# A change to a kernel

A Trainium2 kernel in raw Bass. Each change is traced through the code before it is run; then its result is given, and at the end why.

## The inputs

From the reference program:

~~~python
kernel_name = 'mk_metaformer_d2_conv_nchw96_09e4d5'
~~~

The reference program's inputs, by name, type and shape:

~~~text
x: float32 [2, 96, 256, 256]
L0_conv_qkv_w: float32 [288, 96]
L0_conv_qkv_b: float32 [288]
L0_conv_proj_w: float32 [96, 96]
L0_conv_proj_b: float32 [96]
L0_conv_rel_height: float32 [23, 16]
L0_conv_rel_width: float32 [23, 16]
L0_ffn_W1: float32 [384, 96]
L0_ffn_b1: float32 [384]
L0_ffn_W2: float32 [96, 384]
L0_ffn_b2: float32 [96]
L1_conv_f_w: float32 [96, 96]
L1_conv_f_b: float32 [96]
L1_conv_v_w: float32 [96, 96]
L1_conv_v_b: float32 [96]
L1_conv_proj_w: float32 [96, 96]
L1_conv_proj_b: float32 [96]
L1_conv_sim_alpha: float32 [1]
L1_conv_sim_beta: float32 [1]
L1_ffn_W1: float32 [384, 96]
L1_ffn_b1: float32 [384]
L1_ffn_W2: float32 [96, 384]
L1_ffn_b2: float32 [96]
~~~

## The kernel

This version passes the check below. Parts that the changes do not touch are left out, as marked.

~~~python
from collections import namedtuple
from contextlib import ExitStack
import numpy as np
import concourse.bass as bass
from concourse import mybir
ALU = mybir.AluOpType
ACT = mybir.ActivationFunctionType
AX = mybir.AxisListType
F32 = mybir.dt.float32
I32 = mybir.dt.int32
F16 = mybir.dt.float16
F8 = mybir.dt.float8e5
BATCH, C, SIDE = 2, 96, 256
# ... lines 14 to 16 left out
WS, HALO = 8, 2
# ... lines 18 to 35 left out
NK = HID // 128
# ... lines 37 to 44 left out
N = QUADS * STRIPS
LAG_B = STRIPS + 2
LAG_C = 2 * STRIPS + 2
# ... lines 48 to 51 left out
        self.sem, self.count, self.lag = sem, count, lag
    def at(self, step, k):
        return step * self.count + (k + 1 - self.lag * self.count)
On = namedtuple("On", "ahead b1 b2 b c1 c2 c3 next_b next_c1 x2 reused")
def stage(n):
    return On(ahead=n + 1 < N, b1=n >= 1, b2=n >= 2, b=LAG_B <= n < LAG_B + N,
              c1=LAG_C <= n < LAG_C + N, c2=LAG_C < n <= LAG_C + N, c3=LAG_C + 1 < n <= LAG_C + N + 1,
              next_b=LAG_B <= n + 1 < LAG_B + N, next_c1=LAG_C <= n + 1 < LAG_C + N,
              x2=n + 2 < N, reused=n > LAG_B)
def build(nc, x, tok, consts, out, x2_kept, xn2_kept, sims_kept, top_xn, top_keys):
    with ExitStack() as ctx:
        def sb(name, shape, dt=F32):
            return ctx.enter_context(nc.sbuf_tensor(name, shape, dt))
        def signal(name, count, lag=0):
            return Signal(ctx.enter_context(nc.semaphore(name)), count, lag)
        def semaphore(name):
            return ctx.enter_context(nc.semaphore(name))
# ... lines 69 to 87 left out
        ident8 = sb("ident8", [128, 128], F8)
# ... lines 89 to 102 left out
        z8 = sb("z8", [128, TILES, C], F8)
        z8t = sb("z8t", [C, 2, 512], F8)
# ... lines 105 to 186 left out
        bank = [ctx.enter_context(nc.psum_tensor(f"bank{i}", [128, 512], F32)) for i in range(2)]
# ... lines 188 to 191 left out
        flipped = ctx.enter_context(nc.psum_tensor("flipped", [128, 2, 512], F32))
        hidden_bank = [flipped[:, i, :] for i in range(2)]
        pv = ctx.enter_context(nc.psum_tensor("pv", [128, 512], F32))
        misc = ctx.enter_context(nc.psum_tensor("misc", [128, 512], F32))
# ... lines 196 to 223 left out
        exp_ready = signal("exp_ready", 2 * TILES)
# ... lines 225 to 239 left out
        fill = [flipped[:, e, :] for e in range(2)]
# ... lines 241 to 246 left out
        zt_ready = signal("zt_ready", 2)
        h_ready = signal("h_ready", 2 * NK)
        h_evac = signal("h_evac", 2 * NK)
# ... lines 250 to 257 left out
        ft_ready = signal("ft_ready", 2, LAG_B)
# ... lines 259 to 308 left out
        def _(sp):
            def load(dst, name, done=const_loaded):
                sp.dma_start(dst, consts[name]).then_inc(done, 16)
# ... lines 312 to 431 left out
            def strip(n, par, on, column=0):
# ... lines 433 to 441 left out
                if on.c1:
# ... lines 443 to 447 left out
                if on.b1:
                    store_x2(n - 1)
                if on.ahead:
# ... lines 451 to 453 left out
            def drain(n, par, on):
                if on.c3:
                    store_out(n, par)
                if on.c1:
# ... lines 458 to 512 left out
            sp.wait_ge(x2_stored, N * 16)
            sp.wait_ge(simw_stored, N * 16 + 16)
        @block.tensor
        def _(pe):
            mm = nc.tensor.matmul
            def setup():
                for sig in (mean_ready, var_ready, rstd_spread, k_ready, v_ready, q_ready, s_ready,
                            flip_ready, pv_ready, heads_flip, proj_ready, pool_ready, zt_flip, h_ready,
                            y_ready, ft_flip, feat_ready, gather_ready, st_flip, mix_ready, zct_flip,
                            hc_ready, yc_ready, centre_pe, agg_pe):
                    pe.sem_inc(sig.sem, 1)
                pe.wait_ge(const_loaded, 16 * n_const)
                for i in range(n_wq):
                    if i >= 2:
                        pe.wait_ge(wq_stored, i - 1)
                    mm(work[i % 2][0:PROW, :], wqx[:, :], wq_m[:, i * 512:(i + 1) * 512],
                       start=True, stop=True).then_inc(wq_psum, 1)
                pe.wait_ge(wq_stored, n_wq)
                pe.wait_ge(setup_dve, 1)
            def mean(n, c):
                if c == 0:
                    pe.wait_ge(x_loaded, n * 32 + 96)
                if c >= 2:
                    pe.wait_ge(centred.sem, centred.at(n, c - 1))
# ... lines 537 to 544 stand in the diff
                    last = mm(misc[0:VT, t:t + 1], squares[c][:, j * VT:(j + 1) * VT],
                              mean_w[:, 0:1], start=True, stop=True)
                last.then_inc(var_ready.sem, 1)
            def spread(n, c):
                if c == 0:
                    pe.wait_ge(rstd_x.sem, rstd_x.at(n, 1))
                    if not isinstance(n, int) or n > 0:
                        pe.wait_ge(v_stored.sem, v_stored.at(n, 0))
                if c < 2:
                    pe.wait_ge(centred.sem, centred.at(n, 3))
                else:
                    pe.wait_ge(normed.sem, normed.at(n, c - 1))
                for j in range(4):
                    t = 4 * c + j
                    last = nc.tensor.transpose(work[spread_bank[c]][0:C, j * VT:(j + 1) * VT],
                                               rs_x[0:VT, t:t + 1].to_broadcast([VT, C]), ident[0:VT, 0:VT])
                last.then_inc(rstd_spread.sem, 1)
            def make_keys(n, c):
                if c == 0:
                    pe.wait_ge(normed.sem, normed.at(n, 3))
                if c < 2:
                    if not isinstance(n, int) or n > 0:
                        pe.wait_ge(s_shifted.sem, s_shifted.at(n, 0))
                else:
                    pe.wait_ge(k_stored.sem, k_stored.at(n, c - 1))
                mm(score[c % 2][0:C, 0:CH], wk[0:PROW, :], xn_new[0:PROW, c * CH:(c + 1) * CH],
                   start=True, stop=True).then_inc(k_ready.sem, 1)
            def make_queries(n, i, on=None):
# ... lines 573 to 580 left out
                dst = work[i % 2][:, :].rearrange("p (w y x) -> p w y x", y=WS, x=WS)
                rows = xn[0:PROW, HALO:HALO + WS, HALO:HALO + QS_].rearrange(
                    "p y (w r x) -> p r y w x", r=2, x=WS)[:, p]
                for j in range(WS):
                    for e in range(2):
                        mm(dst[64 * e:64 * e + 32, :, :, j], wq[0:PROW, p * WS + j, 2 * g + e, :],
                           xt[0:PROW, p, j, :, :], start=True, stop=True,
                           skip_group_check=True, tile_position=(0, 64 * e))
                        last = mm(dst[64 * e + 32:64 * e + 64, :, j, :], wq[0:PROW, 2 * WS + j, 2 * g + e, :],
# ... lines 590 to 592 left out
            def make_main(n, i, dst):
                pe.wait_ge(win_ready.sem, win_ready.at(n, i + 1))
                for j in range(4):
                    last = mm(dst[0][:, j * C:(j + 1) * C], win_xn[:, 4 * i + j, 0:MAIN],
                              wv[0:PROW, :], start=True, stop=True)
                last.then_inc(v_ready.sem, 1)
            def make_rest(n, i, dst):
                pe.wait_ge(rest_ready.sem, rest_ready.at(n, i + 1))
                for j in range(4):
                    last = mm(dst[1][0:C, j * C:(j + 1) * C], win_rest[:, i % 2, j, :],
                              wv[0:PROW, :], start=True, stop=True)
                last.then_inc(v_ready.sem, 1)
            def make_values(n, i, dst):
                make_main(n, i, dst)
                make_rest(n, i, dst)
            def attend(n, k, on):
                ahead, b1, b2 = on.ahead, on.b1, on.b2
                def scores(p):
# ... lines 611 to 617 left out
                    for g in range(NG):
                        for e in range(2):
                            for j in range(2):
                                w = 2 * p + j
                                last = mm(score[e][64 * j:64 * j + 64, g * NKEY:(g + 1) * NKEY],
# ... lines 623 to 627 left out
                def flip(p, e):
# ... lines 629 to 631 left out
                    else:
                        pe.wait_ge(exp_ready.sem, exp_ready.at(n, 2 * p - 1 + e))
                    if on.c3 and p == 1:
                        pe.wait_ge(yc_evac.sem, yc_evac.at(n, 1 + e))
                    if b1 and p in (2, 3, 4):
                        pe.wait_ge(h_evac.sem, h_evac.at(n - 1, 2 * p - 3 + e))
                    if b1 and p == 5:
# ... lines 639 to 649 left out
                def weigh(p):
# ... lines 651 to 659 left out
                    pe.wait_ge(exp_ready.sem, exp_ready.at(n, 2 * p + 2))
                    at = (p % 4) * NH * VC
                    for part in range(4):
                        tok_ = slice(32 * part, 32 * part + 32)
                        mm(pv[tok_, at:at + NH * VC], probs[0:C, p % 2, NH, tok_],
                           vrest[:, 2 * p + part // 2, :, :].rearrange("p i d -> p (i d)"),
                           start=True, stop=False, skip_group_check=True, tile_position=(0, 32 * part))
                    for i in range(NH):
                        for part in range(4):
                            tok_ = slice(32 * part, 32 * part + 32)
                            last = mm(pv[tok_, at + i * VC:at + (i + 1) * VC],
# ... lines 671 to 674 left out
                def flip_heads(b):
                    pe.wait_ge(heads_ready.sem, heads_ready.at(n, b + 1))
                    if b == 0:
                        if ahead:
                            pe.wait_ge(newton_x.sem, newton_x.at(n + 1, 1))
                        if b1:
                            pe.wait_ge(zt_ready.sem, zt_ready.at(n - 1, 2))
                        if on.b:
                            pe.wait_ge(ft_ready.sem, ft_ready.at(n, 2))
                        if on.c1:
# ... lines 685 to 688 left out
                    for j in range(4):
                        last = nc.tensor.transpose(misc[0:C, j * 128:(j + 1) * 128],
                                                   heads_out[:, j, :, :].rearrange("p i d -> p (i d)"),
                                                   ident[:, :])
                    last.then_inc(heads_flip.sem, 1)
                def project(b):
                    pe.wait_ge(heads_t_ready.sem, heads_t_ready.at(n, b + 1))
                    for j in range(4):
                        last = mm(misc[:, j * C:(j + 1) * C], heads_t[0:PROW, j * 128:(j + 1) * 128],
                                  wp[0:PROW, :], start=True, stop=True)
                    last.then_inc(proj_ready.sem, 1)
                scores(0)
                if b1:
                    flip_z(n - 1, 0)
                make_values(n, 0, work)
                for p in range(TILES):
                    if p + 1 < TILES:
                        scores(p + 1)
                    if p == 0:
                        if on.c3:
                            pe.wait_ge(hc_evac.sem, hc_evac.at(n - 1, 6))
                        if on.c2:
                            pe.wait_ge(mixed.sem, mixed.at(n - 1, 2))
                        make_values(n, 1, fill)
                    if p == 0 and ahead:
                        pe.wait_ge(v_stored.sem, v_stored.at(n, 2))
# ... lines 715 to 724 stand in the diff
                                pe.wait_ge(centred.sem, centred.at(n + 1, 3 - u))
                            pe.wait_ge(v_stored.sem, v_stored.at(n, 4))
                            features(n, u)
                    if p == 3 and ahead:
                        variance(n + 1, 2, on)
                    if p == 4:
                        pe.wait_ge(v_stored.sem, v_stored.at(n, 4))
                        if ahead:
                            pe.wait_ge(centred.sem, centred.at(n + 1, 3))
                        if on.c2:
                            pe.wait_ge(zct_ready.sem, zct_ready.at(n, 2))
                        elif on.b:
                            pe.wait_ge(fsq_ready.sem, fsq_ready.at(n, 2))
                            pe.wait_ge(dots_ready.sem, dots_ready.at(n, 2))
                        make_values(n, 2, work)
                    if p == 5:
                        pe.wait_ge(v_stored.sem, v_stored.at(n, 6))
                        make_values(n, 3, work)
                    if p == 6:
                        flip_heads(0)
                        if ahead:
                            spread(n + 1, 0)
                            spread(n + 1, 1)
                    if p == 7:
                        if ahead:
                            spread(n + 1, 2)
                        project(0)
                    flip(p, 0)
                    flip(p, 1)
                    if p >= 1:
                        weigh(p - 1)
                    if p == 0:
                        if ahead:
                            mean(n + 1, 1)
                        if on.c3:
                            pe.wait_ge(exp_ready.sem, exp_ready.at(n, 2))
                            output_c(n, 0)
                            output_c(n, 1)
                    if p == 1 and on.b:
# ... lines 764 to 769 stand in the diff
                    if p == 3 and on.c2:
                        pe.wait_ge(fsq_ready.sem, fsq_ready.at(n, 2))
                        pe.wait_ge(dots_ready.sem, dots_ready.at(n, 2))
                        flip_zc(n, 0)
                        flip_zc(n, 1)
                    if p == 4 and on.c1:
                        if ahead:
                            pe.wait_ge(newton_x.sem, newton_x.at(n + 1, 1))
                        flip_sims(n, on)
                    if p == 5:
                        if b2:
# ... lines 781 to 787 stand in the diff
                    if b1 and p == 4:
# ... lines 789 to 801 stand in the diff
                    make_keys(n + 1, 2)
                    make_queries(n + 1, 1)
                if on.c1:
                    if on.c2:
                        pe.wait_ge(hc_evac.sem, hc_evac.at(n, 5))
                    mix(n, 0, fill)
                if ahead:
                    make_queries(n + 1, 2)
                flip_heads(1)
                if ahead:
                    make_queries(n + 1, 3)
                if on.c1:
                    if on.c2:
                        pe.wait_ge(hc_evac.sem, hc_evac.at(n, 6))
                    mix(n, 1, fill)
                project(1)
                if ahead:
                    make_queries(n + 1, 4)
                    make_queries(n + 1, 5)
                if on.b:
                    pe.wait_ge(heads_ready.sem, heads_ready.at(n, 2))
                    gather(n, k % 2)
            def flip_z(f, u):
                pe.wait_ge(z_ready.sem, z_ready.at(f, u + 1))
                if u == 0:
                    pe.wait_ge(x1_ready.sem, x1_ready.at(f, 2))
# ... lines 828 to 841 stand in the diff
                    pe.wait_ge(h_evac.sem, h_evac.at(f, 0))
                pe.sem_inc(gate, 1)
                mm(hidden_bank[i % 2], w1q[0][:, k * 128:(k + 1) * 128], z8t[:, u, :],
                   start=True, stop=True).then_inc(h_ready.sem, 1)
            def output(f, u):
                pe.wait_ge(h_quant.sem, h_quant.at(f, NK * (u + 1)))
                pe.wait_ge(y_evac.sem, y_evac.at(f, 0))
                pe.wait_ge(h_evac.sem, h_evac.at(f, 2 * NK))
                pe.sem_inc(gate, 1)
                for j in range(4):
                    for k in range(NK):
                        last = mm(fill[u][:, j * C:(j + 1) * C],
                                  h8[:, k, u, j * 128:(j + 1) * 128], w2q[0][:, k, :],
                                  start=(k == 0), stop=(k == NK - 1))
                last.then_inc(y_ready.sem, 1)
            def pool(n, at=SUMS):
                pe.wait_ge(xn2_summed.sem, xn2_summed.at(n, 2))
                for u in range(2):
                    last = mm(pv[0:PROW, at + u:at + u + 1], xn2_sum[:, u, :], pool_w[:, :],
                              start=True, stop=True, skip_group_check=True)
                last.then_inc(pool_ready.sem, 1)
            def flip_features(n, u, par):
                if u == 0:
                    pe.wait_ge(b_loaded, (n - LAG_B) * 16 + 16)
                else:
                    pe.wait_ge(ft_ready.sem, ft_ready.at(n, 1))
                for j in range(4):
                    last = nc.tensor.transpose(misc[0:PROW, j * 128:(j + 1) * 128],
                                               xn2b[par][:, 4 * u + j, :], ident[:, :])
                last.then_inc(ft_flip.sem, 1)
            def features(n, u):
                pe.wait_ge(ft_ready.sem, ft_ready.at(n, u + 1))
                for j in range(4):
                    last = mm(work[u][:, j * (C + EM):(j + 1) * (C + EM)], xn2_t[:, 4 * u + j, :],
                              wfa[:, :], start=True, stop=True)
                last.then_inc(feat_ready.sem, 1)
            def gather(n, par):
                pe.wait_ge(simw_ready.sem, simw_ready.at(n, 1))
                pe.wait_ge(gather_added.sem, gather_added.at(n, 0))
                for u in range(2):
                    for j in range(4):
                        t = 4 * u + j
                        last = mm(pv[SW * j:SW * j + SW, GATHERED:GATHERED + PROW], simw[:, t, :],
# ... lines 885 to 887 left out
            def flip_sims(n, on):
                pe.wait_ge(simw_loaded, (n - LAG_C) * 16 + 16)
                if on.b:
                    pe.wait_ge(ft_ready.sem, ft_ready.at(n, 2))
                for u in range(2):
                    last = nc.tensor.transpose(misc[:, u * 128:(u + 1) * 128],
# ... lines 894 to 896 left out
            def mix(n, u, dst):
                pe.wait_ge(st_ready.sem, st_ready.at(n, 1))
                mm(dst[u][:, 0:4 * C], simw_t[:, u, :], mix_w[:, :, :].rearrange("p t c -> p (t c)"),
                   start=True, stop=True).then_inc(mix_ready.sem, 1)
            def flip_zc(n, u):
                pe.wait_ge(zc_ready.sem, zc_ready.at(n, u + 1))
                pe.sem_inc(gate, 1)
                for j in range(4):
                    last = mm(work[u][0:C, j * 128:(j + 1) * 128], z8c[:, 4 * u + j, :], ident8[:, :],
                              start=True, stop=True)
                last.then_inc(zct_flip.sem, 1)
            def hidden_c(n, i):
                u, k = i // NK, i % NK
                if k == 0:
                    pe.wait_ge(zct_ready.sem, zct_ready.at(n, u + 1))
                pe.wait_ge(hc_evac.sem, hc_evac.at(n, max(i - 1, 0)))
                pe.sem_inc(gate, 1)
                mm(hidden_bank[i % 2], w1q[1][:, k * 128:(k + 1) * 128], z8ct[:, u, :],
                   start=True, stop=True).then_inc(hc_ready.sem, 1)
            def output_c(n, u):
                pe.wait_ge(hc_quant.sem, hc_quant.at(n - 1, NK * (u + 1)))
                pe.sem_inc(gate, 1)
                for j in range(4):
                    for k in range(NK):
                        last = mm(fill[u][:, j * C:(j + 1) * C],
                                  h8c[:, k, u, j * 128:(j + 1) * 128], w2q[1][:, k, :],
                                  start=(k == 0), stop=(k == NK - 1))
                last.then_inc(yc_ready.sem, 1)
            def strip(n, k, on):
                attend(n, k, on)
                if not on.ahead:
                    pe.wait_ge(hc_evac.sem, hc_evac.at(n, 6))
                    pe.wait_ge(mixed.sem, mixed.at(n, 2))
                    flip_z(n, 0)
                    flip_z(n, 1)
                    for i in range(2 * NK):
                        hidden(n, i)
                    output(n, 0)
                    output(n, 1)
                    pe.wait_ge(gather_added.sem, gather_added.at(n, 1))
                    pool(n - 1)
                    pool(n, SUMS + 2)
            def drain(n, k, on):
                if on.c3:
                    pe.wait_ge(hc_evac.sem, hc_evac.at(n, 0))
                    pe.wait_ge(y_evac.sem, y_evac.at(N, 0))
                    output_c(n, 0)
                    output_c(n, 1)
                if on.b:
                    pe.wait_ge(st_ready.sem, st_ready.at(n, 0))
                    pe.wait_ge(zt_ready.sem, zt_ready.at(N, 0))
                    flip_features(n, 0, k % 2)
                    flip_features(n, 1, k % 2)
                if on.c2:
                    pe.wait_ge(mixed.sem, mixed.at(n, 0))
                    flip_zc(n, 0)
                    flip_zc(n, 1)
                    if on.c3:
                        pe.wait_ge(yc_evac.sem, yc_evac.at(n, 2))
                    for i in range(NK):
                        hidden_c(n, i)
                if on.c1:
# ... lines 959 to 969 left out
                if on.c1:
                    if on.c2:
                        pe.wait_ge(zct_ready.sem, zct_ready.at(n, 2))
                    mix(n, 0, work)
                    mix(n, 1, work)
                if on.b:
                    gather(n, k % 2)
            def edge(r, n, centres, mixing, on):
# ... lines 978 to 980 left out
                if on.ahead:
# ... lines 982 to 986 left out
                if centres:
                    mm(misc[0:C, 0:M1], wft[:, :], pooled[:, :, :].rearrange("p a b -> p (a b)"),
                       start=True, stop=True).then_inc(centre_pe.sem, 1)
                if mixing:
                    pe.wait_ge(gather_added.sem, gather_added.at(n - 1, 1))
                    mm(work[0][0:PROW, 256:256 + EM], sums_em[:, :], sel16[:, :], start=True, stop=True
                       ).then_inc(agg_pe.sem, 1)
                    pe.wait_ge(agg_dve.sem, agg_dve.at(r, 1))
                    mm(work[0][0:C, 0:EM], wvt1[:, :], flat, start=True, stop=True)
                    mm(work[0][0:C, 32:32 + EM], sel96[:, :], flat, start=True, stop=True
                       ).then_inc(agg_pe.sem, 1)
                if centres:
                    pe.wait_ge(centre_dve.sem, centre_dve.at(r, 3))
                    mm(misc[0:C, 8:8 + M1], block24[:, :], centre_sq[:, :],
                       start=True, stop=True).then_inc(centre_pe.sem, 1)
                if mixing:
                    pe.wait_ge(agg_dve.sem, agg_dve.at(r, 4))
                    for j in range(4):
                        last = mm(work[0][SW * j:SW * j + EM, 64:64 + C],
# ... lines 1006 to 1008 left out
                if centres:
                    pe.wait_ge(centre_dve.sem, centre_dve.at(r, 6))
                    mm(misc[0:PROW, 16:16 + EM], wfe[:, :], centre_b[:, :, :].rearrange("p e m -> p (e m)"),
# ... lines 1012 to 1019 left out
            for n in (-2, -1, 0):
# ... lines 1021 to 1028 left out
                for c in range(3):
                    make_keys(n, c)
# ... lines 1031 to 1054 left out
        def _(act):
            run = nc.scalar.activation
            def setup():
                for sig in (squared, k_stored, v_stored, q_stored, exp_ready, heads_t_ready, zt_ready,
                            h_evac, h_quant, y_evac, ft_ready, fsq_ready, exp_n_ready, st_ready,
                            zct_ready, hc_evac, hc_quant, yc_evac):
                    act.sem_inc(sig.sem, 1)
                for i in range(n_wq):
                    act.wait_ge(wq_psum, i + 1)
                    run(wq_flat[0:PROW, i * 512:(i + 1) * 512], work[i % 2][0:PROW, :], ACT.Copy,
                        scale=float(DH) ** -0.5).then_inc(wq_stored, 1)
                act.wait_ge(setup_dve, 1)
            def square(n, c):
                act.wait_ge(centred.sem, centred.at(n, c + 1))
                if c == 0:
# ... lines 1070 to 1072 left out
                    elif n > -2:
                        act.wait_ge(top_keys_stored, 16 * (n + 2))
                run(squares[c], xn_new[0:C, c * CH:(c + 1) * CH], ACT.Square).then_inc(squared.sem, 1)
            def store_keys(n, c):
                act.wait_ge(k_ready.sem, k_ready.at(n, c + 1))
                run(kst[0:C, TOP + c * CH:TOP + (c + 1) * CH], score[c % 2][0:C, 0:CH], ACT.Copy
                    ).then_inc(k_stored.sem, 1)
            def store_queries(n, i):
                p, g = i // NG, i % NG
                act.wait_ge(q_ready.sem, q_ready.at(n, i + 1))
                run(queries[:, g, p:NW:2, :], work[i % 2][:, :].rearrange("p (w t) -> p w t", t=64),
                    ACT.Copy).then_inc(q_stored.sem, 1)
            def store_main(n, i, src):
                act.wait_ge(v_ready.sem, v_ready.at(n, 2 * i + 1))
                run(vmain[:, 4 * i:4 * i + 4, :, 0:DH],
                    src[0][:, 0:4 * C].rearrange("p (w i d) -> p w i d", w=4, i=NH),
                    ACT.Copy).then_inc(v_stored.sem, 1)
            def store_rest(n, i, src):
                act.wait_ge(v_ready.sem, v_ready.at(n, 2 * i + 2))
                act.wait_ge(v_masked.sem, v_masked.at(n, max(i - 1, 0)))
                run(vstage[:, i % 2, :, :, :],
                    src[1][0:C, 0:4 * C].rearrange("p (w i d) -> p w i d", w=4, i=NH),
                    ACT.Copy).then_inc(v_stored.sem, 1)
            def store_values(n, i, src):
                store_main(n, i, src)
                store_rest(n, i, src)
            def attend(n, on):
                ahead, b1 = on.ahead, on.b1
                def heads(b):
                    act.wait_ge(heads_flip.sem, heads_flip.at(n, b + 1))
                    run(heads_t[0:C, :], misc[0:C, :], ACT.Copy).then_inc(heads_t_ready.sem, 1)
                if b1:
                    store_z(n - 1, 0)
                store_values(n, 0, work)
                for p in range(TILES):
                    if p == 0:
                        store_values(n, 1, fill)
                    if p == 1 and ahead:
# ... lines 1111 to 1118 stand in the diff
                            square_features(n, 0)
                            square_features(n, 1)
                    if p == 4:
                        store_values(n, 2, work)
                    if p == 5:
                        store_values(n, 3, work)
                    if p == 6:
                        heads(0)
                    act.wait_ge(flip_ready.sem, flip_ready.at(n, 2 * p + 1))
                    if p >= 2:
                        act.wait_ge(pv_ready.sem, pv_ready.at(n, p - 1))
                    run(probs[:, p % 2, 0:NG, :].rearrange("p i n -> p (i n)"),
                        flipped[:, 0, 0:NG * 128], ACT.Exp).then_inc(exp_ready.sem, 1)
                    act.wait_ge(flip_ready.sem, flip_ready.at(n, 2 * p + 2))
                    run(probs[:, p % 2, NG:NH + 1, :].rearrange("p i n -> p (i n)"),
                        flipped[:, 1, :], ACT.Exp).then_inc(exp_ready.sem, 1)
                    if p == 0:
                        if on.c3:
                            output_c(n, 0)
                            output_c(n, 1)
                    if p == 1:
                        if on.b:
                            flip_features(n, 0)
                        if b1:
                            hidden(n - 1, 0)
                            hidden(n - 1, 1)
# ... lines 1145 to 1150 stand in the diff
                        quantise(n - 1, 1)
                    if p == 3:
                        if on.c2:
                            store_zc(n, 0)
                            store_zc(n, 1)
                        if b1:
                            hidden(n - 1, 4)
                            hidden(n - 1, 5)
                            quantise(n - 1, 2)
                            quantise(n - 1, 3)
                    if p == 4:
                        if b1:
                            quantise(n - 1, 4)
                            quantise(n - 1, 5)
                        if on.c1:
                            store_sims(n)
# ... lines 1167 to 1172 stand in the diff
                    if p == 6 and on.b:
                        similarity(n)
                    if on.c2 and p in (6, 7):
# ... lines 1176 to 1183 stand in the diff
                heads(1)
                if ahead:
                    store_queries(n + 1, 2)
                    store_queries(n + 1, 3)
                    store_queries(n + 1, 4)
                if on.c2:
                    quantise_c(n, 4)
                    quantise_c(n, 5)
                if ahead:
                    store_queries(n + 1, 5)
# ... lines 1194 to 1200 stand in the diff
                run(h16[:, i % 4, :], hidden_bank[i % 2], ACT.Copy).then_inc(h_evac.sem, 1)
            def quantise(f, i):
                act.wait_ge(h_biased.sem, h_biased.at(f, i + 1))
                act.wait_ge(y_ready.sem, y_ready.at(f, 0))
                act.sem_inc(gate, 1)
                run(h8[:, i % NK, i // NK, :], h16[:, i % 4, :], ACT.Copy, saturate=False
                    ).then_inc(h_quant.sem, 1)
            def output(f, u):
                act.wait_ge(y_ready.sem, y_ready.at(f, u + 1))
                act.wait_ge(x2_ready.sem, x2_ready.at(f, 0))
                run(y16[:, u, :, :], fill[u][:, 0:4 * C].rearrange("p (t c) -> p t c", c=C),
                    ACT.Copy).then_inc(y_evac.sem, 1)
            def ffn(f):
                for u in range(2):
                    store_z(f, u)
                for i in range(2 * NK):
                    hidden(f, i)
                    if i >= 1:
                        quantise(f, i - 1)
                quantise(f, 2 * NK - 1)
                for u in range(2):
                    output(f, u)
            def flip_features(n, u):
                act.wait_ge(ft_flip.sem, ft_flip.at(n, u + 1))
                run(xn2_t[:, 4 * u:4 * u + 4, :],
                    misc[0:PROW, :].rearrange("p (t n) -> p t n", n=128), ACT.Copy
                    ).then_inc(ft_ready.sem, 1)
            def square_features(n, u):
                act.wait_ge(feat_ready.sem, feat_ready.at(n, u + 1))
                act.wait_ge(norm2_ready.sem, norm2_ready.at(n, 0))
                run(feat_sq[:, 4 * u:4 * u + 4, :],
                    work[u][:, 0:4 * (C + EM)].rearrange("p (t c) -> p t c", c=C + EM)[:, :, 0:C],
                    ACT.Square).then_inc(fsq_ready.sem, 1)
            def similarity(n):
                act.wait_ge(cos_ready.sem, cos_ready.at(n, 1))
                run(sims[:, :, :], cosines[:, :, :], ACT.Exp, bias=beta[:, :], scale=alpha[:, :]
                    ).then_inc(exp_n_ready.sem, 1)
            def store_sims(n):
                act.wait_ge(st_flip.sem, st_flip.at(n, 1))
                run(simw_t[:, :, :], misc[:, 0:256].rearrange("p (u n) -> p u n", n=128), ACT.Copy
                    ).then_inc(st_ready.sem, 1)
            def store_zc(n, u):
                act.wait_ge(zct_flip.sem, zct_flip.at(n, u + 1))
                act.sem_inc(gate, 1)
                run(z8ct[:, u, :], work[u][0:C, :], ACT.Copy, saturate=False).then_inc(zct_ready.sem, 1)
            def hidden_c(n, i):
                act.wait_ge(hc_ready.sem, hc_ready.at(n, i + 1))
                act.wait_ge(hc_quant.sem, hc_quant.at(n, max(i - 3, 0)))
                run(h16c[:, i % 4, :], hidden_bank[i % 2], ACT.Copy).then_inc(hc_evac.sem, 1)
            def quantise_c(n, i):
# ... lines 1251 to 1253 left out
                run(h8c[:, i % NK, i // NK, :], h16c[:, i % 4, :], ACT.Copy, saturate=False
                    ).then_inc(hc_quant.sem, 1)
            def output_c(n, u):
                act.wait_ge(yc_ready.sem, yc_ready.at(n, u + 1))
                act.wait_ge(xc_ready.sem, xc_ready.at(n, 0))
                run(y16c[:, u, :, :], fill[u][:, 0:4 * C].rearrange("p (t c) -> p t c", c=C),
                    ACT.Copy).then_inc(yc_evac.sem, 1)
            def strip(n, on):
                attend(n, on)
                if not on.ahead:
                    ffn(n)
            def drain(n, on):
# ... lines 1266 to 1278 left out
                if on.c1:
# ... lines 1280 to 1291 left out
            for n in (-2, -1, 0):
                for c in range(3):
                    square(n, c)
                for c in range(3):
                    store_keys(n, c)
# ... lines 1297 to 1316 left out
        def _(dve):
# ... lines 1318 to 1347 left out
            def cast_weights(layer):
                last = V.tensor_copy(w1q[layer][:, :], w1f[:, :], saturate=False)
                last = V.tensor_copy(w2q[layer][:, :, :], w2f[:, :, :], saturate=False)
                last = V.tensor_copy(b1e[:, :], b1f[:, :], saturate=False)
                V.tensor_copy(b2e[:, :], b2f[:, :], saturate=False).then_inc(setup_cast, 1)
# ... lines 1353 to 1356 left out
            def setup():
# ... lines 1358 to 1376 left out
                V.tensor_copy(ident8[:, :], ident[:, :], saturate=False)
# ... lines 1378 to 1382 left out
            def centre_x(n, c):
                if c == 0:
                    if not isinstance(n, int) or n > 0:
                        dve.wait_ge(halo_ready.sem, halo_ready.at(n, 1))
                    elif n > -2:
# ... lines 1388 to 1393 left out
            def variance(n):
                dve.wait_ge(var_ready.sem, var_ready.at(n, 3))
                V.tensor_scalar(rs_b_chain[0][0:VT, 32:44], misc[0:VT, 0:12], 1e-6, None, ALU.add
# ... lines 1397 to 1402 left out
            def attend(n, on, par, slot):
                ahead, b1 = on.ahead, on.b1
# ... lines 1405 to 1418 left out
                def residual(b):
                    dve.wait_ge(proj_ready.sem, proj_ready.at(n, b + 1))
                    dve.wait_ge(res_loaded, n * 16 + 16)
                    V.tensor_tensor(x1[:, 4 * b:4 * b + 4, :], x_tok[:, 4 * b:4 * b + 4, :],
                                    misc[:, 0:4 * C].rearrange("p (t c) -> p t c", c=C), ALU.add
                                    ).then_inc(x1_ready.sem, 1)
                for p in range(TILES):
                    dve.wait_ge(s_ready.sem, s_ready.at(n, p + 1))
                    sc = scores_x[:, :, 0:NG * NKEY].rearrange("p e (g k) -> p e g k", g=NG)
                    V.tensor_reduce(maxes[:, p % 2, :, :], sc, AX.X, ALU.max).then_inc(max_ready.sem, 1)
                    dve.wait_ge(max_ready.sem, max_ready.at(n, p + 1))
                    if p >= 2:
                        dve.wait_ge(flip_ready.sem, flip_ready.at(n, 2 * p - 2))
                    V.tensor_tensor(shifted_r[:, p % 2, :, :].rearrange("p (e g) k -> p e g k", e=2),
                                    sc[:, :, :, MAIN:NKEY],
                                    maxes[:, p % 2, :, :, None].to_broadcast([128, 2, NG, REST]),
                                    ALU.subtract)
                    V.tensor_tensor(shifted[:, p % 2, :, :].rearrange("p (e g) k -> p e g k", e=2),
                                    sc[:, :, :, 0:MAIN],
                                    maxes[:, p % 2, :, :, None].to_broadcast([128, 2, NG, MAIN]),
                                    ALU.subtract).then_inc(s_shifted.sem, 1)
                    if p == 0:
                        if on.c2:
                            stats_c(n, 1 - par)
                        if b1:
                            ffn_stats(n - 1, 1)
                    if ahead and p in (1, 2):
                        centre_x(n + 1, 2 * p - 2)
                        if p == 1:
# ... lines 1448 to 1453 stand in the diff
                        hidden(n - 1, 2 * p - 5)
                    if p == 2 and on.c3:
                        output_c(n, 0, par)
                        output_c(n, 1, par)
                    if p == 3:
                        if on.b:
                            compare(n, 0)
                            compare(n, 1)
                        if on.c2:
                            normalise_c(n, 1 - par)
                    if not ahead and p == 4 and on.b:
                        squares_sum(n, 0)
                        squares_sum(n, 1)
                        lengths(n)
                    if ahead and p == 4:
                        variance(n + 1)
                        dve.wait_ge(newton_x.sem, newton_x.at(n + 1, 1))
                        if on.b:
                            squares_sum(n, 0)
                            squares_sum(n, 1)
                            lengths(n)
                        at, parts, cols = (0, 128, 44) if on.b else (32, VT, 12)
                        rsqrt_seed(rs_b_chain, newton_x, parts, cols, at)
                        third_order(rs_b_chain, n + 1, parts, cols, newton_x, 2, at)
                    if p == 5:
                        if ahead:
# ... lines 1480 to 1484 left out
                        elif on.b:
# ... lines 1486 to 1489 left out
                    if p == 6:
                        if b1:
# ... lines 1492 to 1496 left out
                    if p == 7:
                        if ahead:
                            normalise_x(n + 1, 0)
                            normalise_x(n + 1, 1)
                        if on.c2:
                            hidden_c(n, 0)
                            hidden_c(n, 1)
                        if ahead:
                            normalise_x(n + 1, 2)
                        residual(0)
                        if on.c2:
                            hidden_c(n, 2)
                            hidden_c(n, 3)
                if b1:
                    next_stats(n - 1)
                normalise(1)
                ffn_stats(n, 0)
                if b1:
                    pool_stats(n - 1)
                ffn_normalise(n, 0, b1)
                ffn_apply(n, 0)
                if on.c2:
                    hidden_c(n, 4)
# ... lines 1520 to 1528 stand in the diff
            def ffn_stats(n, u):
                dve.wait_ge(x1_ready.sem, x1_ready.at(n, u + 1))
                for t in range(4 * u, 4 * u + 4):
                    last = V.bn_stats(bn6[:, t, :], x1[:, t, :])
                last.then_inc(ffn_bn.sem, 1)
                dve.wait_ge(ffn_bn.sem, ffn_bn.at(n, 2 * u + 1))
                dve.sem_inc(gate, 1)
                for t in range(4 * u, 4 * u + 4):
                    last = V.bn_aggr(mv[:, t, :], bn6[:, t, :])
                last.then_inc(ffn_bn.sem, 1)
            def ffn_normalise(n, u, with_stream, with_c=False):
                at, cols, base = (4 + TILES) * u, 4, 8 * u
                if with_c:
                    dve.wait_ge(c_bn.sem, c_bn.at(n + 1, 2))
                    V.tensor_scalar(rs_v[:, at + 4:at + 4 + TILES], mv_z[:, :, 1], 1e-5, None, ALU.add)
                dve.wait_ge(ffn_bn.sem, ffn_bn.at(n, 2 * u + 2))
                V.tensor_scalar(rs_v[:, at:at + 4], mv[:, 4 * u:4 * u + 4, 1], 1e-5, None, ALU.add
                                ).then_inc(newton_f.sem, 1)
                dve.wait_ge(newton_f.sem, newton_f.at(n, base + 1))
                finals = [(0, 4, rs_y[:, at:at + 4], rstd_f)]
                if with_stream:
                    cols = 4 + TILES
                    finals += [(4, TILES, mr[:, :, 1], newton_c)]
# ... lines 1552 to 1555 left out
            def ffn_apply(n, u):
# ... lines 1557 to 1560 left out
                for t in range(4 * u, 4 * u + 4):
                    last = V.tensor_scalar(z8[:, t, :], x1[:, t, :], mv[:, t, 0:1],
                                           rs_y[:, at + t - 4 * u:at + t - 4 * u + 1],
                                           ALU.subtract, ALU.mult, saturate=False)
                last.then_inc(z_ready.sem, 1)
            def hidden(f, i):
                dve.wait_ge(h_evac.sem, h_evac.at(f, i + 1))
                V.tensor_scalar(h16[:, i % 4, :], h16[:, i % 4, :],
                                b1q[0][:, i % NK:i % NK + 1], 0.0, ALU.add, ALU.max
                                ).then_inc(h_biased.sem, 1)
# ... lines 1571 to 1593 left out
            def strip(n, on, slot, par=0):
                attend(n, on, par, slot)
                if not on.ahead:
# ... lines 1597 to 1599 left out
                    for i in range(2 * NK):
                        hidden(n, i)
# ... lines 1602 to 1667 left out
            def mix(n, u, par, src):
                dve.wait_ge(mix_ready.sem, mix_ready.at(n, u + 1))
                dve.wait_ge(xc_loaded, (n - LAG_C) * 16 + 16)
                V.tensor_tensor(xc[par][:, 4 * u:4 * u + 4, :], xc[par][:, 4 * u:4 * u + 4, :],
                                src[u][:, 0:4 * C].rearrange("p (t c) -> p t c", c=C), ALU.add
                                ).then_inc(mixed.sem, 1)
# ... lines 1674 to 1690 left out
            def normalise_c(n, par):
# ... lines 1692 to 1694 left out
                for t in range(TILES):
                    last = V.tensor_scalar(z8c[:, t, :], xc[par][:, t, :], mv_z[:, t, 0:1],
                                           rs_c_chain[3][:, t:t + 1], ALU.subtract, ALU.mult, saturate=False)
# ... lines 1698 to 1712 left out
            def drain(n, on, par):
# ... lines 1714 to 1732 left out
                if on.c1:
                    mix(n, 0, par, work)
                    mix(n, 1, par, work)
# ... lines 1736 to 1740 left out
            def edge(r, n, centres, mixing):
# ... lines 1742 to 1744 left out
                if centres:
                    dve.wait_ge(centre_pe.sem, centre_pe.at(r, 1))
                    V.tensor_copy(centre[:, :], misc[0:C, 0:M1]).then_inc(centre_dve.sem, 1)
# ... lines 1748 to 1764 left out
                if centres:
                    dve.wait_ge(centre_pe.sem, centre_pe.at(r, 2))
                    V.tensor_scalar(rs_b_chain[0][0:C, 0:M1], misc[0:C, 8:8 + M1], 1e-24, None, ALU.max
# ... lines 1768 to 1774 left out
                if centres:
# ... lines 1776 to 1791 left out
                    V.tensor_copy(wfa[:, C:C + EM], misc[0:PROW, 16:16 + EM]).then_inc(centre_dve.sem, 1)
# ... lines 1793 to 1831 left out
        def _(pool):
# ... lines 1833 to 1905 left out
            def strip(n, on, column=0):
# ... lines 1907 to 1910 left out
                elif on.ahead:
# ... lines 1912 to 1918 left out
                if on.ahead:
# ... lines 1920 to 1964 left out
        at = ((h % 2) * NG + h // 2) * DH
        for par in range(2):
# ... lines 1967 to 2043 left out
~~~

## The check

Each version is built for the chip and then run in the instruction-level simulator with its race detector on. The run must end, and the outputs must be finite and agree with the reference within bounds. A version can fail by a data race, a semaphore race, a deadlock, NaN or inf, wrong values, a read of memory that it has not written, or a refusal by the build. The simulator fills memory that was never written with NaN and refuses most reads of bytes that still belong to an earlier tile. The race detector takes semaphore waits and drains, with what follows from them, as order. Queue order serves between TensorE's matmuls and transposes, except in the row-tile case below; on another engine it does not order a compute instruction's write after an earlier compute instruction's read, whatever the distance. It also counts as data races, when nothing orders them, two engines on one PSUM bank and 32-partition quadrant, reads included; two matmuls from different row tiles of one tiling mode into one bank and quadrant; and two Pool instructions in which different Q7 cores both read or both write the same 16 partitions, the cores being counted from each operand's start partition. A wait on an engine's compute instruction covers its earlier compute instructions. Most reads of SBUF or PSUM bytes last written under another tensor's name are refused, padding included.

## Change 1, to the kernel above

~~~diff
--- before.py
+++ after.py
@@ -537,8 +537,10 @@
                 mm(work[c % 2][0:PROW, 0:CH], mean_w[:, :], x_flat[0:C, c * CH:(c + 1) * CH],
                    start=True, stop=True).then_inc(mean_ready.sem, 1)
             def variance(n, c, on=None):
-                if c == 0 and on and on.b1:
-                    pe.wait_ge(zt_ready.sem, zt_ready.at(n - 2, 2))
+                if c == 0 and on and on.b:
+                    pe.wait_ge(ft_ready.sem, ft_ready.at(n - 1, 2))
+                elif c == 0 and on and on.b1:
+                    pe.wait_ge(zt_ready.sem, zt_ready.at(n - 2, 1))
                 pe.wait_ge(squared.sem, squared.at(n, c + 1))
                 for j in range(4):
                     t = 4 * c + j
@@ -715,10 +717,6 @@
                         mean(n + 1, 0)
                     if p == 1 and ahead:
                         mean(n + 1, 2)
-                    if p == 2 and b1:
-                        if on.b:
-                            pe.wait_ge(ft_ready.sem, ft_ready.at(n, 2))
-                        flip_z(n - 1, 1)
                     if p == 2 and on.b:
                         for u in range(2):
                             if ahead:
@@ -764,6 +762,11 @@
                         if b1:
                             pe.wait_ge(zt_ready.sem, zt_ready.at(n - 1, 1))
                         flip_features(n, 0, k % 2)
+                    if p == 2 and b1:
+                        pe.wait_ge(exp_ready.sem, exp_ready.at(n, 6))
+                        pe.wait_ge(h_evac.sem, h_evac.at(n - 1, 2))
+                        flip_z(n - 1, 1)
+                        hidden(n - 1, 2)
                     if p == 2 and ahead:
                         variance(n + 1, 0, on)
                         variance(n + 1, 1, on)
@@ -781,7 +784,8 @@
                             pool(n - 2)
                     if b1 and p in (1, 2, 3):
                         pe.wait_ge(exp_ready.sem, exp_ready.at(n, 2 * p + 2))
-                        hidden(n - 1, 2 * p - 2)
+                        if p != 2:
+                            hidden(n - 1, 2 * p - 2)
                         hidden(n - 1, 2 * p - 1)
                     if p == 1 and on.b:
                         flip_features(n, 1, k % 2)
@@ -789,13 +793,13 @@
                         pe.wait_ge(exp_ready.sem, exp_ready.at(n, 10))
                         output(n - 1, 0)
                         output(n - 1, 1)
+                    if p == 7 and ahead:
+                        make_keys(n + 1, 0)
+                        make_keys(n + 1, 1)
                     if on.c2 and p in (5, 6, 7):
                         pe.wait_ge(exp_ready.sem, exp_ready.at(n, 2 * p + 2))
                         hidden_c(n, 2 * p - 10)
                         hidden_c(n, 2 * p - 9)
-                if ahead:
-                    make_keys(n + 1, 0)
-                    make_keys(n + 1, 1)
                 weigh(TILES - 1)
                 if ahead:
                     make_queries(n + 1, 0)
@@ -828,14 +832,17 @@
                 else:
                     pe.wait_ge(zt_ready.sem, zt_ready.at(f, 1))
                 pe.sem_inc(gate, 1)
+                dst = fill[1] if u else misc
                 for j in range(4):
-                    last = mm(misc[0:C, j * 128:(j + 1) * 128], z8[:, 4 * u + j, :], ident8[:, :],
+                    last = mm(dst[0:C, j * 128:(j + 1) * 128], z8[:, 4 * u + j, :], ident8[:, :],
                               start=True, stop=True)
                 last.then_inc(zt_flip.sem, 1)
             def hidden(f, i):
                 u, k = i // NK, i % NK
                 if k == 0:
                     pe.wait_ge(zt_ready.sem, zt_ready.at(f, u + 1))
+                if i == 3:
+                    pe.wait_ge(zt_ready.sem, zt_ready.at(f, 2))
                 if i >= 2:
                     pe.wait_ge(h_evac.sem, h_evac.at(f, i - 1))
                 else:
@@ -1111,8 +1118,6 @@
                         square(n + 1, 0)
                         square(n + 1, 1)
                     if p == 2:
-                        if b1:
-                            store_z(n - 1, 1)
                         if ahead:
                             square(n + 1, 2)
                         if on.b:
@@ -1145,6 +1150,7 @@
                         if on.b:
                             flip_features(n, 1)
                     if p == 2 and b1:
+                        store_z(n - 1, 1)
                         hidden(n - 1, 2)
                         hidden(n - 1, 3)
                         quantise(n - 1, 0)
@@ -1167,6 +1173,9 @@
                         if b1:
                             output(n - 1, 0)
                             output(n - 1, 1)
+                    if p == 7 and ahead:
+                        store_keys(n + 1, 0)
+                        store_keys(n + 1, 1)
                     if on.c2 and p in (5, 6, 7):
                         hidden_c(n, 2 * p - 10)
                         hidden_c(n, 2 * p - 9)
@@ -1176,8 +1185,6 @@
                         quantise_c(n, 2 * p - 12)
                         quantise_c(n, 2 * p - 11)
                 if ahead:
-                    store_keys(n + 1, 0)
-                    store_keys(n + 1, 1)
                     store_queries(n + 1, 0)
                     store_keys(n + 1, 2)
                     store_queries(n + 1, 1)
@@ -1194,7 +1201,7 @@
             def store_z(f, u):
                 act.wait_ge(zt_flip.sem, zt_flip.at(f, u + 1))
                 act.sem_inc(gate, 1)
-                run(z8t[:, u, :], misc[0:C, :], ACT.Copy, saturate=False).then_inc(zt_ready.sem, 1)
+                run(z8t[:, u, :], (fill[1] if u else misc)[0:C, :], ACT.Copy, saturate=False).then_inc(zt_ready.sem, 1)
             def hidden(f, i):
                 act.wait_ge(h_ready.sem, h_ready.at(f, i + 1))
                 act.wait_ge(h_quant.sem, h_quant.at(f, max(i - 3, 0)))
@@ -1448,6 +1455,7 @@
                             centre_x(n + 1, 1)
                     if p == 1 and b1:
                         ffn_normalise(n - 1, 1, False, on.c2)
+                    if p == 2 and b1:
                         ffn_apply(n - 1, 1)
                     if b1 and p in (3, 4, 5):
                         hidden(n - 1, 2 * p - 6)
@@ -1520,9 +1528,10 @@
                     hidden_c(n, 5)
                 if on.c1:
                     mix(n, 0, par, fill)
-                    mix(n, 1, par, fill)
                 if on.b:
                     best_of(n)
+                if on.c1:
+                    mix(n, 1, par, fill)
                 residual(1)
                 if on.b:
                     add_gathered(n)
~~~

### Trace

1. The hunks, in order.
- `variance`: the c==0 wait becomes `ft_ready.at(n - 1, 2)` under on.b, else `zt_ready.at(n - 2, 1)`. It guards `misc`.
- PE p==2: the early `flip_z(n - 1, 1)` and its `ft_ready` wait are removed.
- PE p==2, after the flips: waits on `exp_ready` 6 and `h_evac` 2, then `flip_z(n - 1, 1)` and `hidden(n - 1, 2)`.
- The later hidden pair skips its first member when p is 2.
- PE p==7: `make_keys` 0 and 1 now come before `hidden_c`.
- `flip_z`: u=1 goes to `fill[1]` instead of `misc`. `hidden` gains a wait on `zt_ready` 2 at i==3.
- ACT: `store_z(n - 1, 1)` follows the p==2 exps, `store_keys` 0 and 1 move to p==7, and `store_z` reads `fill[1]` for u=1.
- DVE: `ffn_apply(n - 1, 1)` moves from p==1 to p==2, and `mix(n, 1)` moves after `best_of`.

2. `variance` is called as `variance(n + 1, 0, on)`, so `n - 1` there is strip n and `n - 2` is strip n-1. Does `misc` stay guarded? With on.b, its users before this point are `flip_z(n-1, 0)`, then `flip_features(n, 0)`, which waits `zt_ready.at(n - 1, 1)`, then `flip_features(n, 1)`. ACT's copies raise `ft_ready` to 2, and `variance` waits for that. Without on.b, only `flip_z(n-1, 0)` has used it, and `zt_ready` 1 covers its reader. With u=1 gone from `misc`, value 1 suffices.

3. The removed early block took `pe.wait_ge(ft_ready.sem, ft_ready.at(n, 2))` with it. `features(n, 1)` waits `ft_ready.at(n, u + 1)`, which is 2, before reading `xn2_t`, so the features lose nothing.

4. Names: `fill = [flipped[:, e, :] ...]` and `hidden_bank = [flipped[:, i, :] ...]`, so `fill[1]` and `hidden_bank[1]` are the same PSUM bank. Every access to it next to `flip_z` u=1 and `store_z` u=1 therefore matters. NK is taken as 3, from hidden indices 0 to 5 in `attend` and the wait on `2 * p - 3 + e` reaching 6 at p=4.

5. Steady strip, p==2. Earlier content of `flipped[:, 1]` is hidden 1, evacuated by ACT, then flip(2, 1), read by the second Exp of p=2. PE waits `exp_ready.at(n, 6)`, which is that Exp, and `h_evac.at(n - 1, 2)`. Then `flip_z` writes the bank, and `hidden(n - 1, 2)` writes bank 0, whose Exp is the fifth and is also covered. Next PE access to bank 1: `hidden(n - 1, 3)`, with u=1, k=0, which waits `zt_ready.at(f, 2)`. ACT's `store_z` increments that on completion. flip(3, 1) waits `h_evac` 4. The bank is ordered here.

6. Can the steady strip deadlock at p==2? ACT runs both Exps of p=2, `store_z(n-1, 1)`, then hidden 2 and 3. PE order is flip(2,0), flip(2,1), weigh(1), `flip_z`, hidden 2, variance, hidden 3. Each ACT wait is on an earlier PE item, apart from `h_quant`, whose total of earlier strips is already met. `z_ready` 2 comes from DVE at p=2: its shift needs scores(2), issued at PE p=1; `centre_x(n+1, 2)` needs mean 2, issued at PE p=1; `ffn_apply` follows. Lines 1557 to 1560 of `ffn_apply` are left out. No printed cycle appears.

7. `ffn_apply` now runs one trip after `ffn_normalise(n-1, 1, ...)`. The printed DVE work between them, the reduce and shifts for p=2 and `centre_x`, names neither `rs_y` nor `mv`. The left-out bodies are not judged.

8. `make_keys` at p==7: `normed.at(n+1, 3)` comes from DVE `normalise_x(n + 1, 2)` at p==7. Before it DVE runs `hidden_c(n, 0)` and `hidden_c(n, 1)`, fed by PE and ACT at p==5; spread 2 is issued at PE p==7 ahead of the flips. `s_shifted.at(n+1, 0)` equals all shifts of strip n, and DVE makes the eighth at the top of its p=7 body. ACT places `store_keys` before `hidden_c` likewise. `make_keys` follows scores(7) on PE, and ACT's `store_keys` writes to `kst` wait for `k_ready`.

9. `mix(n, 1, fill)` after `best_of`: PE's next use of `fill[1]` waits on `mixed` in `attend` (`mixed.at(n - 1, 2)`) before `make_values(n, 1, fill)`. PE has no wait for `mixed` before project(1), so residual(1) still gets its input.

10. The last strip, n = N-1, takes `if not on.ahead`. PE runs:
`flip_z(n, 0)`, `flip_z(n, 1)`, `for i in range(2 * NK): hidden(n, i)`.
ACT's `ffn` runs `store_z(f, 0)`, `store_z(f, 1)`, then hidden 0 onward. Entry to `fill[1]` is fine: `mixed.at(n, 2)` is waited and weigh(7) waited `exp_ready` 16. The question is what keeps the next writer of that bank off until ACT has read it.

11. Walk the waits. `flip_z(n, 1)` waits `zt_ready.at(f, 1)` and writes `flipped[0:96, 1, :]`. hidden(n, 0): k=0, u=0, so it waits `zt_ready.at(f, 1)`, already met, plus `h_evac.at(f, 0)`, which is the total of earlier strips; it writes bank 0. hidden(n, 1): u=0, k=1, so `if k == 0` is skipped; `if i == 3` is skipped; `if i >= 2` is false, so the wait is `pe.wait_ge(h_evac.sem, h_evac.at(f, 0))`, already met. It then writes all 128 partitions of `hidden_bank[1]`.

12. Does anything else order it after `store_z(n, 1)`? `pe.sem_inc(gate, 1)` is an increment, not a wait. `zt_ready` 2 is first waited at i=3, two matmuls later. PE queue order puts hidden 1 after `flip_z(n, 1)` only; ACT's read needs `zt_flip` 2, signalled as that flip completes, while hidden 0 and 1 are already free to go. Before the change `store_z(n, 1)` read `misc`, a different bank, so no wait was needed.

13. The pair is a PE write and an ACT read of the same bytes in quadrants 0 to 2 of one bank, with no semaphore between them. The PSUM page of the Trainium skill says a TensorE write and a ScalarE read on one bank and quadrant at once collide and are not arbitrated. `z8t[:, 1, :]` could also take hidden values, but the unordered pair is met first.

14. Weighing: the steady strip holds, its riskiest access closed by `zt_ready.at(f, u + 1)` at i=3. The tail strip is unguarded at i=1 on every schedule, since no chain joins the two. The forecast is that the race detector will report a data race on `flipped` bank 1 between hidden 1 on PE and `store_z` u=1 on ACT in the last strip. The left-out lines leave a small chance of something else.

Verdict before the run: it fails with a data race (chance of passing: 5 in 100).

### Result

The version failed with a data race.

~~~text
PsumBankConflict: PSUM bank conflict (core 0): Activation READ(flipped) and the earlier PE WRITE(flipped) both use PSUM bank 5, partitions 0-31, and nothing orders them: the earlier instruction is PE instruction #94434 and engine Activation is only synchronized with PE instructions through #94432.
Prior Instruction I-78505 :  PE Matmult out=[dt.float32@flipped_set+512:[[1024, 128], [1, 512]]] in=[dt.float8e5@z8t_set:[[1024, 96], [1, 512]], dt.float8e5@w1q0_set+128:[[384, 96], [1, 128]]] start_tensor_calc=True stop_tensor_calc=True tile_size=(128, 128) tile_position=(0, 0)  update:S[h_ready]++1
Current Instruction I-83599 : ACT Activation out=[dt.float8e5@z8t_set+512:[[1024, 96], [1, 512]]] in=[dt.float32@flipped_set+512:[[1024, 96], [1, 512]], 0, 1, 0] func=ActivationFunctionType.Copy  update:S[zt_ready]++1
~~~

## Trying a fix

Steps 10 to 12 found this fault. PE #94434, reading `w1q0_set+128` into `flipped_set+512`, is last-strip `hidden(n, 1)`; the Activation into `z8t_set+512` is `store_z(n, 1)`, synchronized only through #94432. The tail needs a wait for `zt_ready` 2 before `hidden` 1; inside `hidden` it would deadlock the steady p==1.

~~~diff
--- before.py
+++ after.py
@@ -937,4 +937,5 @@
                     flip_z(n, 0)
                     flip_z(n, 1)
+                    pe.wait_ge(zt_ready.sem, zt_ready.at(n, 2))
                     for i in range(2 * NK):
                         hidden(n, i)
~~~

ACT's `ffn` issues both `store_z` calls before its first `hidden`, so `zt_ready` 2 needs only the two flips already issued and the new wait cannot close a cycle. It orders the read of `flipped` bank 1 before `hidden` 1. The steady strips keep their wait at i==3. What remains is a fault hidden behind this one, most likely in the moved keys, `ffn_apply` or `mix`, whose surroundings are partly left out. Chance of passing: 84 in 100.

The patched version passed the check.

The patched version passed, so the tail order and the absence of a deadlock there are confirmed in the simulator; it was not run on a chip. The patch cures the fault and keeps every hunk of the change. It gives up one overlap: `hidden(n, 0)` writes the other bank, yet now also waits for `store_z(n, 1)`. No other printed place needs mending. The moved keys, `ffn_apply` and `mix` passed only together, so none is proven alone.

## Why change 1 failed

The deciding rule is the check's: two engines on one PSUM bank and 32-partition quadrant need an order, reads included. Before the change the flip and its copy used `misc`, which `hidden` never writes. A chip could be harmed too, if the two overlap in time: the Trainium skill's PSUM page says such a collision raises an error and spoils reads, and hidden 1 can also overwrite data not yet copied (not run).

The trace in hindsight. Steps 11 and 12 decided it, and both hold: an increment of `gate` orders nothing, and the total of earlier strips was already met. Step 4 took NK as 3 from indices; the message supports it, since the `w1q0` row is 384 wide, three times 128. The patched version adds only the tail wait, so the outcome that steps 2 to 9 argue for in the steady strips now has a simulator pass behind it. Steps 6 and 7 still rest in part on left-out bodies. No second fault was named.

To carry over. When a PSUM transfer is moved to a bank that another stage also writes, check every call site, the tail strip included: the next writer of that bank and 32-partition quadrant on another engine than the reader must be ordered after the reader's completion, by its own wait or through one that it already follows. An order after the producer alone is not enough.
